# A change to a kernel

A Trainium2 kernel in Tile. Each change is traced through the code before it is run; then its result is given, and at the end why.

## The kernel

This version passes the check below. Parts that the changes do not touch are left out, as marked.

~~~python
import math
from contextlib import ExitStack
import concourse.bass as bass
import concourse.tile as tile
from concourse import bass_isa, mybir
from concourse.masks import make_identity
from concourse._compat import with_exitstack
F32 = mybir.dt.float32
BF16 = mybir.dt.bfloat16
FP8 = mybir.dt.float8e4
I32 = mybir.dt.int32
AF = mybir.ActivationFunctionType
ALU = mybir.AluOpType
AX = mybir.AxisListType
PSUM = bass.MemoryType.PSUM
P = 128
D = 256
S = 64
TG = 4
NTOK = TG * P
# ... lines 21 to 25 left out
class Linear:
# ... lines 27 to 31 left out
        self.bias = new([D], BF16, "l2_fb")
        dec.load(self.bias, dec.ins["l2_fb"].broadcast_to([P, D]))
        col = dec.small(1, "wmax", bufs=1)
        nc.vector.tensor_reduce(col, w, AX.XY, ALU.max, apply_absolute_value=True)
        self.ws, rws = self.all_max(col, "w")
        self.wq = new([2, D], FP8, "wq")
        nc.vector.tensor_scalar(self.wq, w, rws, None, ALU.mult, saturate=False)
# ... lines 39 to 57 left out
    def parts(self, g, pool, bank):
        nc, dec = self.nc, self.dec
        x, st = dec.X[g], {}
        def turn():
            st["ps"] = [dec.transpose4([x[:, t, c * P : (c + 1) * P] for t in range(TG)], "xt") for c in range(2)]
        def quantized():
            st["xq"] = pool.tile([P, 2, NTOK], FP8, tag="xq8", name="xq8", bufs=1)
            for c in range(2):
                nc.vector.tensor_scalar(st["xq"][:, c, :], st["ps"][c], self.rxs, None, ALU.mult, saturate=False)
        def tiles(t0):
            ps = bank("o8").rearrange("p (t d) -> p t d", t=2)
            for i in range(2):
                at = (t0 + i) * P
# ... lines 71 to 78 left out
        ends = dec.normalized_parts(x, x)
        return [turn, quantized, lambda: tiles(0), lambda: tiles(2), *ends]
class L1Ffn:
    EPS = 1e-8
    def __init__(self, dec, shared):
        self.dec, self.nc, self.shared, self.state = dec, dec.nc, shared, {}
        self.ident = shared.tile([P, P], BF16, tag="ident", name="ident")
        self.nc.vector.tensor_copy(self.ident, dec.ident)
    def load(self):
        dec, names = self.dec, ("l1_wg", "l1_wu", "l1_wd")
        self.raw = [dec.weight(name) for name in names]
        both = dec.ring.tile([P, 2, WCOLS], BF16, tag="w", name="l1_signs")
        self.out = [both[:, 0], both[:, 1], self.raw[2]]
        self.signs = []
        for w, out, name in zip(self.raw, self.out, names):
            n = dec.ins[name].shape[1]
            dec.load(w.rearrange("p (c n) -> p c n", n=n), dec.ins[name].rearrange("(c p) n -> p c n", p=P))
            self.signs.append(out.rearrange("p (c n) -> p c n", n=n))
# ... lines 97 to 108 left out
    def quantize(self, g, pool=None):
# ... lines 110 to 114 left out
        st = {}
# ... lines 116 to 136 left out
    def turn(self, g, banks, row_banks, pool=None):
        nc, dec, pool = self.nc, self.dec, pool or self.shared
        xq, am = self.state[g]
        flat = lambda ps: ps if len(ps.shape) == 2 else ps.rearrange("p i n -> p (i n)")
        ps = flat(banks).bitcast(BF16).rearrange("p (c n) -> p c n", c=2)
        for c in range(2):
            for t in range(TG):
                nc.tensor.transpose(ps[:, c, t * P : (t + 1) * P], xq[:, t, c * P : (c + 1) * P], self.ident)
        xt = pool.tile([P, 2, NTOK], BF16, tag="xt", name="xt")
        nc.scalar.copy(xt, ps)
        ps = flat(row_banks)
        for t in range(TG):
            nc.tensor.matmul(
                ps[:, t * P : (t + 1) * P], am[:, t : t + 1].broadcast_to([P, P]), dec.ident, start=True, stop=True
            )
        rows = pool.tile([P, NTOK], F32, tag="rows", name="rows")
        nc.scalar.copy(rows, ps)
        self.state[g] = xt, rows, am
class Decoder:
    def __init__(self, ctx, tc, ins, out):
        self.ctx, self.tc, self.nc = ctx, tc, tc.nc
        self.ins, self.out = ins, out
        self.n_groups = ins["x"].shape[0] // NTOK
        self.turn = 0
    def pool(self, ctx, name, bufs=2, **kw):
        return ctx.enter_context(self.tc.tile_pool(name=name, bufs=bufs, **kw))
    def copy(self, out, in_):
        self.turn ^= 1
        if self.turn:
            self.nc.scalar.copy(out, in_)
        else:
            self.nc.vector.tensor_copy(out, in_)
    def bank(self, name, tag="mm", bufs=4):
        return self.psum.tile([P, 512], F32, tag=tag, name=name, bufs=bufs)
    def small(self, n, tag, bufs=6):
        return self.smallp.tile([P, n], F32, tag=tag, name=tag, bufs=bufs)
    def rsqrt(self, out, in_, scale, eps):
        nc = self.nc
        nc.vector.tensor_scalar(out, in_, scale, eps, ALU.mult, ALU.add)
        n = out.shape[-1]
        nc.gpsimd.tensor_tensor(out, out, self.neg_half[:, :n], ALU.pow)
    def transpose4(self, in_blocks, name):
        ps = self.bank(name, tag="tr", bufs=2)
# ... lines 180 to 182 left out
    def transposed(self, src, pool, tag, bufs=None):
        xt = pool.tile([P, 2, NTOK], F32, tag=tag, name=tag, bufs=bufs)
# ... lines 185 to 188 left out
    def mean_rstd(self, src, n_tiles, eps):
        nc = self.nc
        n = src.shape[-1]
        parts = (n + 511) // 512
        st = self.smallp.tile([P, n_tiles, 6 * parts], F32, tag="bnst", name="bnst", bufs=4)
        mv = self.smallp.tile([P, n_tiles, 2], F32, tag="bnmv", name="bnmv", bufs=4)
# ... lines 195 to 200 left out
        rstd = self.small(n_tiles, "rstd", bufs=4)
        self.rsqrt(rstd, mv[:, :, 1], 1.0, eps)
        return mv, rstd
    def layernorm(self, out, z, eps=1e-5):
        mv, rstd = self.mean_rstd(z, TG, eps)
# ... lines 206 to 212 left out
    def normalized_parts(self, out, z):
        nc, st = self.nc, {}
        def statistics():
            mv, rstd = self.mean_rstd(z, TG, 1e-5)
            st["mv"], st["rstd"] = mv, rstd
        def apply():
            nb = self.small(TG, "nmr", bufs=4)
            rstd = st["rstd"]
            nc.vector.scalar_tensor_tensor(nb, st["mv"][:, :, 0], -1.0, rstd, ALU.mult, ALU.mult)
            for t in range(TG):
                nc.scalar.activation(
                    out[:, t, :], z[:, t, :], AF.Identity, bias=nb[:, t : t + 1], scale=rstd[:, t : t + 1]
                )
        return [statistics, apply]
    def softmax_rows(self, p, scores, n, scale, sums):
        nc = self.nc
        nb = self.small(n, "nb", bufs=8)
        nc.vector.tensor_reduce(nb, scores, AX.X, ALU.max, negate=True)
        if scale != 1.0:
            nc.vector.tensor_scalar_mul(nb, nb, scale)
        for i in range(n):
            nc.scalar.activation(
# ... lines 235 to 237 left out
                bias=nb[:, i : i + 1],
                scale=scale,
                accum_out=sums[:, i : i + 1],
            )
    def pipeline(self, items, stages):
        state = {}
# ... lines 244 to 250 left out
    def weight(self, name, dtype=F32):
        return self.ring.tile([P, WCOLS], dtype, tag="w", name=name)
    def load(self, out, in_):
        self.nc.sync.dma_start(out=out, in_=in_)
# ... lines 255 to 266 left out
    def add_row(self, ps, row, start=False, stop=True):
        self.nc.tensor.matmul(ps, self.ones_row, row, start=start, stop=stop)
    def run(self, layers):
        tc, nc, ctx = self.tc, self.nc, self.ctx
        self.const = self.pool(ctx, "const", 1)
        self.smallp = self.pool(ctx, "small", 4)
        self.xpool = self.pool(ctx, "xpool", 1)
        self.ring = self.pool(ctx, "ring", 8)
        self.X, self.CT, self.l3_rows = [], [], []
        for g in range(self.n_groups):
            xg = self.xpool.tile([P, TG, D], F32, tag=f"x{g}", name=f"x{g}")
            self.load(xg, self.ins["x"][g * NTOK : (g + 1) * NTOK, :].rearrange("(t p) d -> p t d", p=P))
            self.X.append(xg)
# ... lines 280 to 282 left out
        for g in range(self.n_groups):
            ct = self.xpool.tile([P, 2, NTOK], F32, tag=f"ct{g}", name=f"ct{g}")
            self.load(
                ct, self.ins["ctxT"][:, g * NTOK : (g + 1) * NTOK].rearrange("(c p) n -> p c n", p=P)
            )
            self.CT.append(ct)
# ... lines 289 to 292 left out
        for n in layers:
            with ExitStack() as lctx:
                self.psum = self.pool(lctx, f"psum{n}", 2, space=PSUM, reuse_waits="tile")
                steps[n](lctx)
        for g in range(self.n_groups):
            for t in range(TG):
                at = g * NTOK + t * P
                nc.sync.dma_start(out=self.out[at : at + P, :], in_=self.X[g][:, t, :])
    def constants(self):
# ... lines 302 to 314 left out
        self.same = new(P, "same")
        nc.gpsimd.memset(self.same, NEG)
        for b in range(2):
            nc.gpsimd.memset(self.same[b * S : (b + 1) * S, b * S : (b + 1) * S], 0.0)
# ... lines 319 to 323 left out
        for b in range(2):
            nc.gpsimd.memset(self.tri[b * S : (b + 1) * S, b * S : (b + 1) * S], 1.0)
        keep(self.tri, [[1, P]], 0, -1, 0.0)
        self.causal64 = new(S, "causal64")
        nc.gpsimd.memset(self.causal64, 0.0)
        for b in range(2):
            keep(self.causal64[b * S : (b + 1) * S, :], [[-1, S]], 0, 1, NEG)
        self.in16 = new(8, "in16")
        nc.gpsimd.memset(self.in16, 1.0)
        keep(self.in16, [[-16, 8]], 0, 1, 0.0)
        keep(self.in16, [[16, 8]], 15, -1, 0.0)
        self.in8 = new(4, "in8")
        nc.gpsimd.memset(self.in8, 1.0)
        for r in range(4):
# ... lines 338 to 343 stand in the diff
        self.l0w = [
            w[:, a : a + n].rearrange("p (c n) -> p c n", c=2)
            for a, n in ((0, 256), (256, 32), (288, 512), (800, 512))
        ]
        for t, name in zip(self.l0w, ("l0_kw", "l0_vw", "l0_qw", "l0_ow")):
            self.load(t, ins[name].rearrange("(c p) n -> p c n", p=P))
        self.l0b = self.column("l0_kb"), self.column("l0_qb", 2), self.spread(self.const, "l0_vb", 16)
    def l0_attn(self, ctx):
        nc, ins = self.nc, self.ins
        wk8, wv, wq, wo = self.l0w
        kb, qb, vb = self.l0b
        wk = ctx.enter_context(self.tc.tile_pool(name="l0a", bufs=2, reuse_waits="tile"))
# ... lines 356 to 358 left out
        mask = wk.tile([P, 4, S], BF16, tag="mask", name="mask", bufs=1)
        nc.vector.tensor_copy(mask, self.causal64.unsqueeze(1).broadcast_to([P, 4, S]))
        pair, kbp = (wk.tile([P, 2], F32, tag=n, name=n, bufs=1) for n in ("pair", "kbp"))
        in16 = self.in16.rearrange("p (r i) -> p i r", i=2)
        nc.vector.tensor_reduce(pair, in16, AX.X, ALU.add)
        nc.vector.tensor_scalar(kbp, pair, kb, None, ALU.mult)
        half = lambda b: slice(b * S, (b + 1) * S)
        rows = lambda r: slice(32 * r, 32 * r + 32)
        wide = lambda a: a.unsqueeze(2).broadcast_to([P, 16, S])
        groups, state = {}, {}
        def prepare(g):
            xt = wk.tile([P, 2, NTOK], F32, tag="xt", name="xt", bufs=1)
# ... lines 371 to 373 left out
            xb = wk.tile([P, TG, D], F32, tag="xb", name="xb", bufs=2)
            z = wk.tile([P, TG, D], F32, tag="z", name="z", bufs=2)
            groups[g] = qT, kbd, vbd, xb, z
            def turn():
                for c in range(2):
                    ps = self.transpose4([self.X[g][:, t, c * P : (c + 1) * P] for t in range(TG)], "xt")
                    nc.scalar.copy(xt[:, c, :], ps)
# ... lines 381 to 385 left out
            def keys_values():
                ps = projected(lambda c: wk8[:, c, :])
                for i in range(2):
                    nc.scalar.activation(
                        kbd[:, i, :], ps, AF.Identity, bias=kbp[:, i : i + 1], scale=pair[:, i : i + 1]
# ... lines 391 to 401 left out
                nc.vector.tensor_tensor(v, psv, vb.unsqueeze(1).broadcast_to([P, TG, 16]), ALU.add)
                for b in range(2):
                    nc.sync.dma_start(out=vs[half(b)], in_=v[half(1 - b)])
                groups[g, "v"] = v, vs
            def queries(h):
                if h == 0:
                    nc.gpsimd.tensor_tensor(xb, self.X[g], ob.unsqueeze(1).broadcast_to([P, TG, D]), ALU.add)
                else:
                    v, vs = groups.pop((g, "v"))
                    for h2 in range(2):
                        for b in range(2):
                            nc.gpsimd.tensor_copy(
                                vbd[half(h2), :, b, 16 * h2 : 16 * h2 + 16], (v if b == h2 else vs)[half(h2)]
                            )
                ps = projected(lambda c: wq[:, c, h * P : (h + 1) * P])
                nc.scalar.activation(qT[:, h, :], ps, AF.Identity, bias=qb[:, h : h + 1])
            return [turn, keys_values, lambda: queries(0), lambda: queries(1)]
        def scores(g, t):
            qT, kbd = groups[g][:2]
            ps = self.psum.tile([P, 4, 512], F32, tag="s", name="s", bufs=1)[:, :, : 4 * S]
            for r in range(4):
                nc.tensor.matmul(ps[:, r, :], ident, mask.rearrange("p h k -> p (h k)"), start=True, stop=False)
            for h in range(2):
                for b in range(2):
                    at = t * P + b * S
                    for r in range(4):
                        nc.tensor.matmul(
                            ps[half(b), r, h * P : (h + 1) * P].rearrange("p (i k) -> p i k", i=2),
                            qT[rows(r), h, at : at + S], kbd[rows(r), :, at : at + S],
                            start=False, stop=h == 1,
                        )
            s4 = ps.rearrange("p r (i k) -> p r i k", k=S)
            s = wk.tile([P, 4, 4, S], F32, tag="s", name="s", bufs=4)
            mx = self.small(16, "mx16")
            mx4 = mx.rearrange("p (r i) -> p r i", r=4)
            nc.vector.tensor_reduce(mx4, s4, AX.X, ALU.max)
            nc.vector.tensor_tensor(s, s4, mx4.unsqueeze(3).broadcast_to([P, 4, 4, S]), ALU.subtract)
            return s
        def exponentials(s):
            nc.scalar.activation(s, s, AF.Exp, scale=0.25)
        def probabilities(s):
            s3 = s.rearrange("p r i k -> p (r i) k")
            sm = self.small(16, "sm16")
            nc.vector.tensor_reduce(sm, s3, AX.X, ALU.add)
            nc.vector.reciprocal(sm, sm)
            nc.gpsimd.tensor_tensor(s3, s3, wide(sm), ALU.mult)
        def turned(s):
            pts = []
            for h in range(2):
                ps = self.transpose4(
                    [s[:, r, 2 * h : 2 * h + 2, :].rearrange("p i k -> p (i k)") for r in range(4)], "pt"
                )
                pt = wk.tile([P, 4, P], F32, tag="pt", name="pt", bufs=4)
                nc.scalar.copy(pt.rearrange("p j q -> p (j q)"), ps)
                pts.append(pt)
            return pts
        def values(g, t, pts):
            vbd = groups[g][2]
            pso = self.bank("ot", tag="ot", bufs=1)
            for h in range(2):
                for b in range(2):
                    for j in range(4):
                        nc.tensor.matmul(
                            pso[32 * j : 32 * j + 32, h * P + b * S : h * P + (b + 1) * S],
                            vbd[:, t, b, :], pts[h][:, j, half(b)], start=True, stop=True,
                        )
            ot = wk.tile([P, 2, P], F32, tag="ot", name="ot")
            nc.scalar.copy(ot.rearrange("p h q -> p (h q)"), pso[:, : 2 * P])
            return ot
        def output(g, t, ot):
            ps = self.bank("o", tag="acc", bufs=1)
            for h in range(2):
                nc.tensor.matmul(ps[:, :D], ot[:, h, :], wo[:, h, :], start=h == 0, stop=h == 1)
# ... lines 475 to 530 stand in the diff
        if g % 2 == 0:
            self.cn = self.weight("cn").rearrange("p (g t d) -> p g t d", g=2, t=TG)
        cn = self.cn[:, g % 2]
        self.load(cn, self.ins["ctx"][g * NTOK : (g + 1) * NTOK, :].rearrange("(t p) d -> p t d", p=P))
        return cn
    def l0_both(self, ctx):
        nc, ins = self.nc, self.ins
# ... lines 538 to 546 stand in the diff
            ("l0_wu", "l0_su", HID, 2),
            ("l0_wd", "l0_sd", D, HC),
        ):
            sc = self.spread(wk, sc_name, n)
            raw = self.weight(name, I32)
            full = ins[name].shape[0] // P
            r3 = raw[:, : parts * n].rearrange("p (c n) -> p c n", c=parts)
            w3 = raw.bitcast(F32)[:, : parts * n].rearrange("p (c n) -> p c n", c=parts)
            self.load(r3[:, :full, :], ins[name][: full * P, :].rearrange("(c p) n -> p c n", p=P))
            blocks = [(slice(0, P), c) for c in range(full)]
            if full < parts:
                rest = slice(0, ins[name].shape[0] - full * P)
                self.load(r3[rest, full, :], ins[name][full * P :, :])
                blocks.append((rest, full))
            for rows, c in blocks:
                nc.vector.scalar_tensor_tensor(
                    w3[rows, c, :], r3[rows, c, :], -128.0, sc[rows], ALU.add, ALU.mult
                )
# ... lines 565 to 638 stand in the diff
            n = min(P, HID - h0)
            pg, pu = self.bank("gate", tag="gu", bufs=3), self.bank("up", tag="gu", bufs=3)
            for ps, w in ((pg, wg), (pu, wu)):
                for c in range(2):
                    nc.tensor.matmul(ps[:n], w[:, c, h0 : h0 + n], xt[:, c, :], start=c == 0, stop=c == 1)
            h = wk.tile([P, NTOK], F32, tag="hid", name="hid", bufs=4)
            nc.scalar.activation(h[:n], pg[:n], AF.Silu)
            nc.vector.tensor_tensor(h[:n], h[:n], pu[:n], ALU.mult)
            state[g, "h", i] = h, n
        def down(g, i):
            h, n = state.pop((g, "h", i))
            if i == 0:
                state[g, "acc"] = [
                    self.psum.tile([P, 2, D], F32, tag="acc", name="acc", bufs=2) for _ in range(2)
                ]
            for t in range(TG):
                nc.tensor.matmul(
                    state[g, "acc"][t // 2][:, t % 2, :], h[:n, t * P : (t + 1) * P], wd[:n, i, :],
                    start=i == 0 and t % 2 == 0, stop=i == HC - 1, skip_group_check=True,
                )
            if i < HC - 1:
                return
# ... lines 661 to 674 stand in the diff
                if behind:
                    behind()
                if u - 1 in at:
# ... lines 678 to 713 stand in the diff
        nc.vector.tensor_copy(ident, self.ident)
        mask = wk.tile([P, TG, P], BF16, tag="mask", name="mask", bufs=1)
        nc.vector.tensor_copy(mask, self.same.unsqueeze(1).broadcast_to([P, TG, P]))
        flat = lambda a: a.rearrange("p t n -> p (t n)")
        state = {}
        def ring(name):
            return self.bank(name, tag="tr", bufs=3)
        def rows_turned(g):
            xt = wk.tile([P, 2, NTOK], F32, tag="xt", name="xt")
            for c, copy in enumerate((nc.scalar.copy, nc.vector.tensor_copy)):
# ... lines 724 to 726 left out
                copy(xt[:, c, :], ps)
            xb = wk.tile([P, TG, D], F32, tag="xb", name="xb", bufs=3)
            nc.gpsimd.tensor_tensor(xb, self.X[g], bo.unsqueeze(1).broadcast_to([P, TG, D]), ALU.add)
            state[g] = xt, xb
        def keys_values(g):
            xt, xb = state[g]
            out = []
            for name, w_, b_ in (("kT", wkk, bk), ("vT", wvv, bv)):
# ... lines 735 to 738 left out
                nc.scalar.activation(t_, ps, AF.Identity, bias=b_)
                out.append(t_)
            state[g] = *out, xb
        def scores(g):
            kT, vT, xb = state[g]
            ps = self.bank("s", tag="s", bufs=1)
            for t in range(TG):
                cols = slice(t * P, (t + 1) * P)
                nc.tensor.matmul(
                    ps[:, cols], vT[:, cols], kT[:, cols], start=t == 0, stop=False, skip_group_check=True
                )
            nc.tensor.matmul(ps, ident, flat(mask), start=False, stop=True, skip_group_check=True)
            s, sm = wk.tile([P, TG, P], F32, tag="s", name="s"), self.small(TG, "sm4")
            self.softmax_rows(s, ps.rearrange("p (t i) -> p t i", t=TG), TG, 1.0 / DH, sm)
            nc.vector.reciprocal(sm, sm)
            ps = ring("v")
            for t in range(TG):
                nc.tensor.transpose(ps[:, t * P : (t + 1) * P], vT[:, t * P : (t + 1) * P], self.ident)
            v = wk.tile([P, TG, DH], F32, tag="v", name="v")
            nc.scalar.copy(flat(v), ps)
            state[g] = s, sm, v, xb
        def turned(g):
            ps = ring("pt")
            for t in range(TG):
                nc.tensor.transpose(ps[:, t * P : (t + 1) * P], state[g][0][:, t, :], self.ident)
            pt = wk.tile([P, TG, P], F32, tag="pt", name="pt")
            nc.vector.tensor_copy(flat(pt), ps)
            return pt
        def values(g, pt):
            v, ps = state[g][2], ring("ot")
            for t in range(TG):
                nc.tensor.matmul(ps[:, t * P : (t + 1) * P], v[:, t, :], pt[:, t, :], start=True, stop=True)
            ot = wk.tile([P, NTOK], F32, tag="ot", name="ot")
            nc.scalar.copy(ot, ps)
            return ot
        def output(g, ot):
            _, sm, _, xb = state.pop(g)
            z = wk.tile([P, TG, D], F32, tag="z", name="z")
            for t in range(TG):
                if t % 2 == 0:
                    ps = self.psum.tile([P, 2, D], F32, tag="acc", name="o", bufs=2)
                nc.tensor.matmul(ps[:, t % 2, :], ot[:, t * P : (t + 1) * P], wo, start=True, stop=True)
# ... lines 781 to 785 left out
        with self.tc.manual_schedule(engines={mybir.EngineType.PE}):
            for i in range(n + 2):
                if i < n:
                    rows_turned(i)
                if i >= 2:
                    pt = turned(i - 2)
# ... lines 792 to 797 left out
    def l1_both(self, ctx):
        shared = self.pool(ctx, "l1b", 1)
        later, first = [], L1Ffn(self, shared)
        for body in (self.l1_xattn, self.l1_ffn):
            with ExitStack() as part:
                self.psum = self.pool(part, "psum_" + body.__name__, 2, space=PSUM, reuse_waits="tile")
                body(part, shared, later, first)
    def l1_xattn(self, ctx, shared, later, first):
        nc, ins = self.nc, self.ins
        wk = self.pool(ctx, "l1x", 2)
        bank = lambda name: self.psum.tile([P, 2, D], F32, tag="b", name=name, bufs=8)
        gamma = self.spread(self.const, "l1_gamma", 1)
        scale = 1.0 / math.sqrt(8.0)
        NB = 4
        both = [self.weight(f"l1x{i}").rearrange("p (i j c) -> p i j c", i=2, j=4) for i in range(NB)]
        xr, cr = [w[:, 0] for w in both], [w[:, 1] for w in both]
        vt = [wk.tile([P, 2, 16, 32], F32, tag=f"vt{i}", name="vt", bufs=1) for i in range(2)]
# ... lines 815 to 831 left out
        state = {}
        def load(g, t):
            i = (g * TG + t) % NB
            if t == 0:
                nc.sync.dma_start(out=xd[g].rearrange("(t p) d -> p t d", p=P), in_=self.X[g])
            for r in range(4):
                rows = slice(t * P + 32 * r, t * P + 32 * r + 32)
                part = slice(32 * r, 32 * r + 8)
                self.load(
                    cr[i][part],
                    ins["ctx"][g * NTOK + rows.start : g * NTOK + rows.stop, :].rearrange("(j d) c -> d j c", d=8),
                )
                self.load(xr[i][part], xd[g][rows, :].rearrange("(j d) c -> d j c", d=8))
            self.load(xr[i][8:P:32].rearrange("r j q -> r (j q)"), none)
# ... lines 846 to 882 left out
        def values(g, t):
            v = vt[t % 2]
            src = self.CT[g][:, :, t * P : (t + 1) * P].rearrange("p c (h d) -> p c h d", d=8)
            for c in range(2):
                nc.gpsimd.tensor_copy(v[:, c, :, :8], src[:, c])
# ... lines 888 to 900 left out
        def store(i):
# ... lines 902 to 911 left out
            if t == TG - 1:
                sm = shared.tile([NH, D], F32, tag="sm", name="sm", bufs=2)
# ... lines 914 to 918 left out
        NH = 16 * TG
# ... lines 920 to 934 left out
        def normalized(g):
            z = state.pop((g, "z"))
            mv, rstd = self.mean_rstd(z, TG, 1e-5)
# ... lines 938 to 941 left out
        tiles = [(g, t) for g in range(self.n_groups) for t in range(TG)]
# ... lines 943 to 946 left out
        before, turn, wait, units = None, None, 0, 0
        first.load()
        ahead = first.weights() + first.quantize(0) + [lambda: first.turn(0, bank("xt"), bank("rows"))]
        with self.tc.manual_schedule(engines=engines):
            for step in range(n + 2):
# ... lines 952 to 970 left out
                turn = new
# ... lines 972 to 974 left out
    def quantized_rows(self, out, src, n_tiles, n, eps, work, levels):
        nc = self.nc
        mv, rstd = self.mean_rstd(src, n_tiles, eps)
# ... lines 978 to 982 left out
        nc.vector.tensor_reduce(am, work, AX.X, ALU.max, apply_absolute_value=True)
# ... lines 984 to 986 left out
        for t in range(n_tiles):
            w, st, rt = work[:, t, :], s[:, t : t + 1], am[:, t : t + 1]
# ... lines 989 to 995 left out
    def l1_ffn(self, ctx, shared, later, first):
        nc = self.nc
        HC = 8
        wk = ctx.enter_context(self.tc.tile_pool(name="l1f", bufs=2, reuse_waits="tile"))
        wg, wu, wd = first.signs
        state = first.state
# ... lines 1002 to 1012 left out
        def down(g, i):
            h = state.pop((g, i))
            if i == 0:
                state[g, "acc"] = [
                    self.psum.tile([P, 2, D], F32, tag="acc", name="acc", bufs=2) for _ in range(2)
# ... lines 1018 to 1032 left out
        with self.tc.manual_schedule(engines={mybir.EngineType.PE}):
            units = [(g, i) for g in range(self.n_groups) for i in range(HC)]
            parts, wait = [], 0
# ... lines 1036 to 1053 left out
    def l2_l3(self, ctx):
        shared = self.pool(ctx, "l2s", 1)
        linear = Linear(self, shared)
        for body in (self.l2_mix, self.l3_attn):
            with ExitStack() as part:
                self.psum = self.pool(part, "psum_" + body.__name__, 2, space=PSUM, reuse_waits="tile")
                body(part, linear)
    def l2_mix(self, ctx, linear):
        nc, ins = self.nc, self.ins
        EPS, HC, NB = 1.1920929e-07, 8, NTOK // S
        wk = self.pool(ctx, "l2m", 2)
# ... lines 1065 to 1080 left out
        state = {}
        def bank(name):
            return self.bank(name, tag="a", bufs=3)
        def turned(src, out, c):
            ps = bank("tr")
            for t in range(TG):
                nc.tensor.transpose(ps[:, t * P : (t + 1) * P], src[:, t, c * P : (c + 1) * P], self.ident)
            nc.scalar.copy(out, ps)
# ... lines 1089 to 1097 left out
            xt = wk.tile([P, 2, NTOK], F32, tag="xt", name="xt")
# ... lines 1099 to 1154 left out
                    self.psum.tile([P, 2, D], F32, tag="acc", name="acc", bufs=2) for _ in range(2)
# ... lines 1156 to 1199 left out
                def sums(c=c, e=e, ev=ev, pq=pq):
                    nc.vector.tensor_tensor(
                        ev, e[:, 2:4, :], v[:, c, :].unsqueeze(1).broadcast_to([P, 2, NTOK]), ALU.mult
                    )
                    nc.gpsimd.memset(pq[:, :, 0:1], 0.0)
                    for i, add in enumerate((ev[:, 1, :], e[:, 3, :])):
                        nc.vector.tensor_tensor_scan(pq[:, i, 1:], e[:, 1, :], add, 0.0, ALU.mult, ALU.add)
# ... lines 1207 to 1212 left out
                def divided(c=c, pq=pq):
                    nc.vector.reciprocal(pq[:, 1, :NTOK], pq[:, 1, :NTOK])
                    nc.vector.tensor_tensor(y[:, c, :], pq[:, 0, :NTOK], pq[:, 1, :NTOK], ALU.mult)
# ... lines 1216 to 1271 left out
    def heads_transposed(self, wk, src, tag, scale=None, bufs=2):
        ps = self.transpose4([src[:, h, :] for h in range(4)], tag)
# ... lines 1274 to 1281 left out
    def project(self, ps, lhs, w, cols, bias=None):
# ... lines 1283 to 1288 left out
        ps = self.bank("s")
# ... lines 1290 to 1296 left out
        sm = self.small(4, "smh")
# ... lines 1298 to 1302 left out
        pt = self.heads_transposed(wk, s, "pt")
        ps = self.bank("pv")
# ... lines 1305 to 1335 left out
        half = lambda b: slice(b * S, (b + 1) * S)
# ... lines 1337 to 1342 left out
        bias = pool.tile([P, 16, S], F32, tag="bias", name="bias", bufs=1)
# ... lines 1344 to 1349 left out
    def l3_attn(self, ctx, linear):
        nc = self.nc
        EPS = 1e-5
        wk = ctx.enter_context(self.tc.tile_pool(name="l3a", bufs=2, reuse_waits="tile"))
        wq, wkk, wp, wv = (self.big_weight(n) for n in ("l3a_wq", "l3a_wk", "l3a_wproj", "l3a_wv"))
# ... lines 1355 to 1357 left out
        half = lambda b: slice(b * S, (b + 1) * S)
        wide = lambda a, n: a.unsqueeze(2).broadcast_to([P, a.shape[1], n])
        steps = [(g, t, hb) for g in range(self.n_groups) for t in range(TG) for hb in range(2)]
        xts, zs, state, accs = {}, {}, {}, {}
# ... lines 1362 to 1395 left out
        def turn(i, u):
            qT = self.heads_transposed(wk, state.pop((i, "q", u)), "qT", bufs=3)
            kT = self.heads_transposed(wk, state.pop((i, "k", u)), "kT", both, bufs=3)
            state[i, "T", u] = qT, kT
# ... lines 1400 to 1419 left out
        def turned(i):
            s = state[i, "s"][0]
            ps = self.transpose4([s[:, 2 * j : 2 * j + 2, :].rearrange("p h k -> p (h k)") for j in range(4)], "pt")
            pt = wk.tile([P, 4, P], F32, tag="pt", name="pt")
            self.copy(pt.rearrange("p j q -> p (j q)"), ps)
            state[i, "pt"] = pt
# ... lines 1426 to 1524 left out
    def l3_xattn(self, ctx):
        nc, ins = self.nc, self.ins
        EPS = 1e-6
        wk = self.pool(ctx, "l3x", 2)
# ... lines 1529 to 1532 left out
        wo = self.big_weight("l3x_wo")
# ... lines 1534 to 1543 left out
        half = lambda b: slice(b * S, (b + 1) * S)
        steps = [(g, t, hb) for g in range(self.n_groups) for t in range(TG) for hb in range(2)]
        xts, zs, tiles, state = {}, {}, {}, {}
# ... lines 1547 to 1602 left out
        def turned(s):
            ps = self.transpose4([s[:, 2 * j : 2 * j + 2, :].rearrange("p h k -> p (h k)") for j in range(4)], "pt")
            pt = wk.tile([P, 4, P], F32, tag="pt", name="pt")
            self.copy(pt.rearrange("p j q -> p (j q)"), ps)
            return pt
        def values(g, t, hb, pt):
            _, v, vs = tiles[g, t]
            pss = [self.bank("y", tag="y", bufs=2) for _ in range(2)]
            for u in range(2):
                for b in range(2):
                    for h2 in range(2):
                        out = pss[h2].rearrange("p (u j b q) -> p u j b q", u=2, j=2, b=2)
                        nc.tensor.matmul(
                            out[:, u, :, b, :], (v if b == h2 else vs)[half(h2), 2 * hb + u, :],
                            pt[half(h2), 2 * u : 2 * u + 2, half(b)], start=True, stop=True,
                        )
            yts = []
            for h2 in range(2):
                yt = wk.tile([P, 4, P], F32, tag="yt", name="yt", bufs=4)
                self.copy(yt.rearrange("p j q -> p (j q)"), pss[h2])
                yts.append(yt)
            return yts
        def output(g, t, hb, yts):
            if hb == 0:
                tiles[g, t, "acc"] = self.bank("acc", tag="acc", bufs=1)
            acc = tiles[g, t, "acc"]
# ... lines 1629 to 1672 left out
        nc, ins = self.nc, self.ins
# ... lines 1674 to 1677 left out
        nc.vector.tensor_reduce(col, w, AX.X, ALU.add, apply_absolute_value=True)
# ... lines 1679 to 1690 left out
        nc, st = self.nc, {}
# ... lines 1692 to 1710 left out
        half = (n + 1) // 2
# ... lines 1712 to 1722 left out
        wk = self.pool(ctx, "l3f", 2)
        groups, state = {}, {}
        def turn(g):
            xt = wk.tile([P, 2, NTOK], F32, tag="xt", name="xt")
            for c in range(2):
                ps = self.transpose4([self.l3_rows[g][:, t, c * P : (c + 1) * P] for t in range(TG)], "xt")
                nc.scalar.copy(xt[:, c, :], ps)
            groups[g] = xt
# ... lines 1731 to 1745 left out
        def turned(h):
            ht = wk.tile([P, 8, P], F32, tag="ht", name="ht")
            for i in range(2):
                ps = self.transpose4([h[:, 0, (4 * i + j) * P : (4 * i + j + 1) * P] for j in range(4)], "ht")
                nc.scalar.copy(ht[:, 4 * i : 4 * i + 4, :].rearrange("p j t -> p (j t)"), ps)
            return ht
# ... lines 1752 to 1760 left out
        tiles = [(g, t) for g in range(self.n_groups) for t in range(TG)]
# ... lines 1762 to 1854 left out
    arrays, ins = {}, {}
# ... lines 1856 to 1858 left out
        ins[name] = nc.dram_tensor(f"in_{name}", a.shape, mybir.dt.from_np(a.dtype), kind="ExternalInput").ap()
# ... lines 1860 to 1864 left out
~~~

## The check

Each version is built for the chip and then run in the instruction-level simulator with its race detector on. The run must end, and the outputs must be finite and agree with the reference within bounds. A version can fail by a data race, a semaphore race, a deadlock, NaN or inf, wrong values, a read of memory that it has not written, or a refusal by the build. The simulator fills memory that was never written with NaN and refuses most reads of bytes that still belong to an earlier tile. Tile gives a tile its slot at its first write; tiles of one tag take their slots in the order in which the code first writes them, while other ready work may be reordered; a deadlock over slots is found when the kernel is built.

## Change 1, to the kernel above

~~~diff
--- before.py
+++ after.py
@@ -338,6 +338,74 @@
             rows = self.in8[r * 32 : (r + 1) * 32, :]
             keep(rows, [[-8, 4]], 0, 1, 0.0)
             keep(rows, [[8, 4]], 7, -1, 0.0)
+    def tile_sum(self, state, g, t, z, a, b):
+        nc = self.nc
+        if t == 0:
+            state[g, "mv"] = self.smallp.tile([P, TG, 2], F32, tag="bnmv", name="bnmv", bufs=4)
+        st = self.smallp.tile([P, 6], F32, tag="bnst1", name="bnst1", bufs=4)
+        nc.vector.tensor_tensor(z[:, t, :], a, b, ALU.add)
+        nc.vector.bn_stats(st, z[:, t, :])
+        nc.vector.bn_aggr(state[g, "mv"][:, t, :], st)
+    def group_end(self, state, g, x, z, parts=1):
+        nc, mv = self.nc, state.pop((g, "mv"))
+        rstd, nb = self.small(TG, "rstd", bufs=4), self.small(TG, "nmr", bufs=4)
+        self.rsqrt(rstd, mv[:, :, 1], 1.0, 1e-5)
+        def apply(ts):
+            if ts[0] == 0:
+                nc.vector.scalar_tensor_tensor(nb, mv[:, :, 0], -1.0, rstd, ALU.mult, ALU.mult)
+            for i in ts:
+                nc.scalar.activation(
+                    x[:, i, :], z[:, i, :], AF.Identity, bias=nb[:, i : i + 1], scale=rstd[:, i : i + 1]
+                )
+        n = TG // parts
+        return [lambda i=i: apply(range(i * n, i * n + n)) for i in range(parts)]
+    def channel_attention(self, state, p_tile, vt_tile, z_tile, s_banks, o_bank):
+        nc = self.nc
+        half = lambda b: slice(b * S, (b + 1) * S)
+        scale = 1.0 / 16.0
+        def scores(g, t):
+            x, cn = self.X[g], self.cns[g]
+            if t == 0:
+                state[g, "z"] = z_tile()
+            ps = s_banks()
+            for e in range(2):
+                for b in range(2):
+                    nc.tensor.matmul(
+                        ps[:, b, e, :], cn[half(b), t, e * P : (e + 1) * P], x[half(b), t, :], start=True, stop=True
+                    )
+            nb, sm = self.small(4, "nb4"), self.small(4, "sm4x")
+            nc.vector.tensor_reduce(nb, ps, AX.X, ALU.max, negate=True)
+            nc.vector.tensor_scalar_mul(nb, nb, scale)
+            p = p_tile()
+            for b in range(2):
+                for e in range(2):
+                    i = 2 * b + e
+                    nc.scalar.activation(
+                        p[:, b, e, :], ps[:, b, e, :], AF.Exp, bias=nb[:, i : i + 1], scale=scale,
+                        accum_out=sm[:, i : i + 1],
+                    )
+            state[g, t] = p, sm
+        def divided(g, t):
+            p, sm = state[g, t]
+            nc.vector.reciprocal(sm, sm)
+            vt = vt_tile()
+            src = self.CT[g][:, :, t * P : (t + 1) * P].rearrange("p e (b s) -> p b e s", b=2)
+            sums = sm.rearrange("p (b e) -> p b e", b=2)
+            for b in range(2):
+                nc.gpsimd.tensor_tensor(
+                    vt[:, b], src[:, b], sums[:, b].unsqueeze(2).broadcast_to([P, 2, S]), ALU.mult
+                )
+            state[g, t] = p, vt
+        def values(g, t):
+            p, vt = state.pop((g, t))
+            ps = o_bank()
+            for e in range(2):
+                for b in range(2):
+                    nc.tensor.matmul(ps[half(b), :D], vt[:, b, e, :], p[:, b, e, :], start=e == 0, stop=e == 1)
+            z = state[g, "z"]
+            self.tile_sum(state, g, t, z, ps[:, :D], self.X[g][:, t, :])
+            return self.group_end(state, g, self.X[g], state.pop((g, "z"))) if t == TG - 1 else []
+        return scores, divided, values
     def l0_weights(self):
         ins = self.ins
         w = self.weight("l0a")
@@ -475,56 +543,58 @@
             return ps
         def ended(g, t, ps):
             xb, z = groups[g][3:]
-            if t == 0:
-                groups[g, "mv"] = self.smallp.tile([P, TG, 2], F32, tag="bnmv", name="bnmv", bufs=4)
-            mv = groups[g, "mv"]
-            st = self.smallp.tile([P, 6], F32, tag="bnst1", name="bnst1", bufs=4)
-            nc.vector.tensor_tensor(z[:, t, :], ps[:, :D], xb[:, t, :], ALU.add)
-            nc.vector.bn_stats(st, z[:, t, :])
-            nc.vector.bn_aggr(mv[:, t, :], st)
-            if t < TG - 1:
-                return
-            rstd, nb = self.small(TG, "rstd", bufs=4), self.small(TG, "nmr", bufs=4)
-            self.rsqrt(rstd, mv[:, :, 1], 1.0, 1e-5)
-            def shifts():
-                nc.vector.scalar_tensor_tensor(nb, mv[:, :, 0], -1.0, rstd, ALU.mult, ALU.mult)
-            def apply(t0):
-                for i in (t0, t0 + 1):
-                    nc.scalar.activation(
-                        self.X[g][:, i, :], z[:, i, :], AF.Identity, bias=nb[:, i : i + 1], scale=rstd[:, i : i + 1]
-                    )
-            ends.extend([shifts, lambda: apply(0), lambda: apply(2)])
+            self.tile_sum(groups, g, t, z, ps[:, :D], xb[:, t, :])
+            if t == TG - 1:
+                ends.extend(self.group_end(groups, g, self.X[g], z, 2))
         ends = []
         tiles = [(g, t) for g in range(self.n_groups) for t in range(TG)]
         n = len(tiles)
+        four = lambda a: a.rearrange("p r i k -> p (r i k)").rearrange("p (b e d) -> p b e d", b=2, e=2)
+        self.cns = [self.context(g) for g in range(self.n_groups)]
+        next_scores, next_divided, next_values = self.channel_attention(
+            {},
+            lambda: four(wk.tile([P, 4, 4, S], F32, tag="s", name="s", bufs=4)),
+            lambda: wk.tile([P, 4, P], F32, tag="pt", name="pt", bufs=4)[:, :2].rearrange("p b (e s) -> p b e s", e=2),
+            lambda: wk.tile([P, TG, D], F32, tag="z", name="z", bufs=2),
+            lambda: self.psum.tile([P, 4, 512], F32, tag="s", name="s", bufs=1)[:, :2].rearrange(
+                "p b (e d) -> p b e d", e=2
+            ),
+            lambda: self.bank("o", tag="acc", bufs=1),
+        )
         E = mybir.EngineType
         with self.tc.manual_schedule(engines={E.PE, E.Activation, E.DVE, E.Pool}):
             for part in prepare(0):
                 part()
             parts = []
-            for i in range(n + 4):
+            for i in range(n + TG + 2):
                 behind = ends.pop(0) if ends else None
-                if i >= 4:
+                if 4 <= i <= n + 3:
                     ended(*tiles[i - 4], state.pop((i - 4, "ps")))
                 if i < n:
                     g, t = tiles[i]
                     if t == 0 and g + 1 < self.n_groups:
                         parts = prepare(g + 1)
                     state[i, "s"] = scores(g, t)
+                elif i < n + TG:
+                    next_scores(0, i - n)
                 if 1 <= i <= n:
                     probabilities(state[i - 1, "s"])
+                elif n < i <= n + TG:
+                    next_divided(0, i - n - 1)
                 if 3 <= i <= n + 2:
                     state[i - 3, "o"] = values(*tiles[i - 3], state.pop((i - 3, "pt")))
+                if 2 <= i <= n + 1:
+                    state[i - 2, "pt"] = turned(state.pop((i - 2, "s")))
                 if parts:
                     parts.pop(0)()
                 if i < n:
                     exponentials(state[i, "s"])
-                if 2 <= i <= n + 1:
-                    state[i - 2, "pt"] = turned(state.pop((i - 2, "s")))
                 if behind:
                     behind()
                 if 3 <= i <= n + 2:
                     state[i - 3, "ps"] = output(*tiles[i - 3], state.pop((i - 3, "o")))
+                if i >= n + 2:
+                    ends.extend(next_values(0, i - n - 2))
             for part in ends:
                 part()
     def context(self, g):
@@ -538,9 +608,6 @@
         HID = 704
         HC = (HID + P - 1) // P
         wk = ctx.enter_context(self.tc.tile_pool(name="l0b", bufs=2, reuse_waits="tile"))
-        cns = [self.context(g) for g in range(self.n_groups)]
-        half = lambda b: slice(b * S, (b + 1) * S)
-        scale = 1.0 / 16.0
         ws = []
         for name, sc_name, n, parts in (
             ("l0_wg", "l0_sg", HID, 2),
@@ -565,74 +632,21 @@
             ws.append(w3)
         wg, wu, wd = ws
         state, ends = {}, []
-        def ended(g, z):
-            mv = state.pop((g, "mv"))
-            rstd, nb = self.small(TG, "rstd", bufs=4), self.small(TG, "nmr", bufs=4)
-            self.rsqrt(rstd, mv[:, :, 1], 1.0, 1e-5)
-            def apply():
-                nc.vector.scalar_tensor_tensor(nb, mv[:, :, 0], -1.0, rstd, ALU.mult, ALU.mult)
-                for i in range(TG):
-                    nc.scalar.activation(
-                        self.X[g][:, i, :], z[:, i, :], AF.Identity, bias=nb[:, i : i + 1], scale=rstd[:, i : i + 1]
-                    )
-            ends.append(apply)
-        def sums(g, t, z, ps):
-            if t == 0:
-                state[g, "mv"] = self.smallp.tile([P, TG, 2], F32, tag="bnmv", name="bnmv", bufs=4)
-            st = self.smallp.tile([P, 6], F32, tag="bnst1", name="bnst1", bufs=4)
-            nc.vector.tensor_tensor(z[:, t, :], ps, self.X[g][:, t, :], ALU.add)
-            nc.vector.bn_stats(st, z[:, t, :])
-            nc.vector.bn_aggr(state[g, "mv"][:, t, :], st)
-        def scores(g, t):
-            x, cn = self.X[g], cns[g]
-            if t == 0:
-                state[g, "z"] = wk.tile([P, TG, D], F32, tag="z", name="z", bufs=3)
-            ps = self.psum.tile([P, 2, 2, D], F32, tag="s", name="s", bufs=1)
-            for e in range(2):
-                for b in range(2):
-                    nc.tensor.matmul(
-                        ps[:, b, e, :], cn[half(b), t, e * P : (e + 1) * P], x[half(b), t, :], start=True, stop=True
-                    )
-            nb, sm = self.small(4, "nb4"), self.small(4, "sm4x")
-            nc.vector.tensor_reduce(nb, ps, AX.X, ALU.max, negate=True)
-            nc.vector.tensor_scalar_mul(nb, nb, scale)
-            p = wk.tile([P, 2, 2, D], F32, tag="p", name="p", bufs=3)
-            for b in range(2):
-                for e in range(2):
-                    i = 2 * b + e
-                    nc.scalar.activation(
-                        p[:, b, e, :], ps[:, b, e, :], AF.Exp, bias=nb[:, i : i + 1], scale=scale,
-                        accum_out=sm[:, i : i + 1],
-                    )
-            state[g, t] = p, sm
-        def divided(g, t):
-            p, sm = state[g, t]
-            nc.vector.reciprocal(sm, sm)
-            vt = wk.tile([P, 2, 2, S], F32, tag="vt", name="vt", bufs=3)
-            src = self.CT[g][:, :, t * P : (t + 1) * P].rearrange("p e (b s) -> p b e s", b=2)
-            sums_ = sm.rearrange("p (b e) -> p b e", b=2)
-            for b in range(2):
-                nc.gpsimd.tensor_tensor(
-                    vt[:, b], src[:, b], sums_[:, b].unsqueeze(2).broadcast_to([P, 2, S]), ALU.mult
-                )
-            state[g, t] = p, vt
-        def values(g, t):
-            p, vt = state.pop((g, t))
-            ps = self.bank("o", tag="o", bufs=1)
-            for e in range(2):
-                for b in range(2):
-                    nc.tensor.matmul(ps[half(b), :D], vt[:, b, e, :], p[:, b, e, :], start=e == 0, stop=e == 1)
-            z = state[g, "z"]
-            sums(g, t, z, ps[:, :D])
-            if t == TG - 1:
-                ended(g, state.pop((g, "z")))
+        scores, divided, values = self.channel_attention(
+            state,
+            lambda: wk.tile([P, 2, 2, D], F32, tag="p", name="p", bufs=3),
+            lambda: wk.tile([P, 2, 2, S], F32, tag="vt", name="vt", bufs=3),
+            lambda: wk.tile([P, TG, D], F32, tag="z", name="z", bufs=3),
+            lambda: self.psum.tile([P, 2, 2, D], F32, tag="s", name="s", bufs=1),
+            lambda: self.bank("o", tag="o", bufs=1),
+        )
         def turn(g):
             xt = wk.tile([P, 2, NTOK], F32, tag="xt", name="xt")
-            for c, copy in enumerate((nc.scalar.copy, nc.vector.tensor_copy)):
+            for c in range(2):
                 ps = self.bank("xt", tag="gu", bufs=3)
                 for t in range(TG):
                     nc.tensor.transpose(ps[:, t * P : (t + 1) * P], self.X[g][:, t, c * P : (c + 1) * P], self.ident)
-                copy(xt[:, c, :], ps)
+                nc.vector.tensor_copy(xt[:, c, :], ps)
             state[g, "xt"] = xt
         def hidden(g, i):
             xt, h0 = state[g, "xt"], i * P
@@ -661,14 +675,15 @@
             acc = state.pop((g, "acc"))
             z = wk.tile([P, TG, D], F32, tag="z", name="z", bufs=3)
             for t in range(TG):
-                sums(g, t, z, acc[t // 2][:, t % 2, :])
-            ended(g, z)
-        tiles = [(g, t) for g in range(self.n_groups) for t in range(TG)]
+                self.tile_sum(state, (g, 1), t, z, acc[t // 2][:, t % 2, :], self.X[g][:, t, :])
+            ends.extend(self.group_end(state, (g, 1), self.X[g], z))
         units = [(g, i) for g in range(self.n_groups) for i in range(HC)]
-        at = {HC * (g - 1) + t - 2: (g, t) for g, t in tiles}
+        at = {HC * (g - 1) + t - (1 if g == 1 else 2): (g, t) for g in range(1, self.n_groups) for t in range(TG)}
+        self.l1_weights()
         E = mybir.EngineType
         with self.tc.manual_schedule(engines={E.PE, E.Activation, E.DVE, E.Pool}):
-            for u in range(min(at), len(units) + 2):
+            turn(0)
+            for u in range(-1, len(units) + 2):
                 behind = ends.pop(0) if ends else None
                 if 0 <= u < len(units):
                     hidden(*units[u])
@@ -678,36 +693,42 @@
                     divided(*at[u - 1])
                 if u in at:
                     scores(*at[u])
+                if u >= 0 and (u + 1) % HC == 0 and (u + 1) // HC < self.n_groups:
+                    turn((u + 1) // HC)
                 if u >= 2:
                     down(*units[u - 2])
                 if u - 2 in at:
-                    values(*at[u - 2])
-                if (u + 1) % HC == 0 and (u + 1) // HC < self.n_groups:
-                    turn((u + 1) // HC)
+                    ends.extend(values(*at[u - 2]))
+                if u in (HC * 6, HC * 6 + 3):
+                    self.l1_output_weight(u == HC * 6)
             for part in ends:
                 part()
+    def l1_weights(self):
+        ins, DH = self.ins, 128
+        w = self.weight("l1a")
+        wkk = w[:, 0:256].rearrange("p (c n) -> p c n", c=2)
+        wvv = w[:, 256:512].rearrange("p (c n) -> p c n", c=2)
+        self.load(wkk, ins["l1_wk"].rearrange("(c p) n -> p c n", p=P))
+        self.load(wvv, ins["l1_wv"].rearrange("(c p) n -> p c n", p=P))
+        raw = []
+        for i in range(2):
+            r = self.weight(f"l1_wo{i}").rearrange("p (h n) -> p h n", h=8)
+            self.load(r, ins["l1_wo"][i * 8 * DH : (i + 1) * 8 * DH, :].rearrange("(h p) n -> p h n", p=P))
+            raw.append(r.rearrange("p h n -> p n h"))
+        self.l1w = wkk, wvv, w[:, 512:768], w[:, 768:1024], raw
+    def l1_output_weight(self, first):
+        nc = self.nc
+        wo, half, raw = self.l1w[2:]
+        if first:
+            nc.vector.tensor_reduce(wo, raw[0], AX.X, ALU.add)
+        else:
+            nc.vector.tensor_reduce(half, raw[1], AX.X, ALU.add)
+            nc.vector.tensor_tensor(wo, wo, half, ALU.add)
     def l1_attn(self, ctx):
         nc, ins = self.nc, self.ins
         DH = 128
         wk = self.pool(ctx, "l1a", 2)
-        w = self.weight("l1a")
-        wkk = w[:, 0:256].rearrange("p (c n) -> p c n", c=2)
-        wvv = w[:, 256:512].rearrange("p (c n) -> p c n", c=2)
-        wo = w[:, 512:768]
-        self.load(wkk, ins["l1_wk"].rearrange("(c p) n -> p c n", p=P))
-        self.load(wvv, ins["l1_wv"].rearrange("(c p) n -> p c n", p=P))
-        raw = []
-        for i in range(2):
-            r = self.weight(f"l1_wo{i}")
-            self.load(
-                r.rearrange("p (h n) -> p h n", h=8),
-                ins["l1_wo"][i * 8 * DH : (i + 1) * 8 * DH, :].rearrange("(h p) n -> p h n", p=P),
-            )
-            raw.append(r)
-        half = w[:, 768:1024]
-        nc.vector.tensor_reduce(wo, raw[0].rearrange("p (h n) -> p n h", h=8), AX.X, ALU.add)
-        nc.vector.tensor_reduce(half, raw[1].rearrange("p (h n) -> p n h", h=8), AX.X, ALU.add)
-        nc.vector.tensor_tensor(wo, wo, half, ALU.add)
+        wkk, wvv, wo = self.l1w[:3]
         bk, bv = self.column("l1_bk"), self.column("l1_bv_col")
         bo = self.spread(self.const, "l1_bo", D)
         ident = wk.tile([P, P], BF16, tag="ident", name="ident", bufs=1)
~~~

### Trace

1. Hunks in order.
- H1: new helpers `tile_sum`, `group_end`, `channel_attention`; tags `bnmv`, `bnst1`, `rstd`, `nmr`, `nb4`, `sm4x`; reads `self.cns`, `self.CT`, `self.X`.
- H2a: `ended` in `l0_attn` uses the helpers; a group end yields 2 parts instead of 3.
- H2b: `self.cns` is loaded in `l0_attn` (ring tag `w`). Group 0's channel attention runs at the tail on SBUF tags `s` (4), `pt` (4), `z` (2) and PSUM tags `s` (1), `acc` (1). The loop runs to `n + TG + 2`; `turned` moves ahead of `exponentials`.
- H3: `l0_both` loses `cns`, `half`, `scale`.
- H4: `l0_both` takes the helpers; both copies of `turn` go to VectorE.
- H5: the FFN end uses key `(g, 1)`; `at` starts at group 1; `l1_weights()`, then `turn(0)`; the loop starts at -1.
- H6: `turn` moves ahead of `down` and `values`; `l1_output_weight` runs at `u` = 36 and 39; `l1_weights` takes three ring tiles; `l1_attn` reads `self.l1w`.

2. Constants. `HID = 704`, so `HC = (704 + 127) // 128 = 6`. With G groups, `n = 4G` and `len(units) = 6G`. G is `ins["x"].shape[0] // NTOK`, and that shape is not printed. `u == 39` needs `6G + 2 > 39`, so G ≥ 7; below that `wo` is never written before `l1_attn` reads it. The printed lines do not settle G, so this stays open.

3. Tail of `l0_attn`: is `X[0]` final for `next_scores(0, 0)` at `i = n`? Group 0 ends at `i = 7` and its parts pop at 8 and 9, before `n` for G ≥ 3. The last group ends at `i = n + 3`, and its parts pop at `n + 4` and `n + 5`. `next_values(0, t)` runs at `i = n + 2 + t`; t = 3 falls on `n + 5`, the last trip. Its single part is run by `for part in ends`. No `apply` is lost, and `apply` with `ts[0] == 0` writes `nb` before the second part reads it.

4. SBUF tag `s`, 4 slots. `four` flattens 4·4·64 = 1024 = 2·2·256 columns. At `i = n + 1` the live tiles are `s[n-1]` (read by `turned` that trip), `p0` and `p1`. At `n + 2`: `p0..p2`, with `p0` freed by `next_values(0, 0)`. At `n + 3`: `p1..p3`. The peak is 3.

5. Tag `pt`, 4 slots. At `n + 1`, `vt0` is taken while both `pt` of tile n-2 are live: 3. `values(n-2)` frees two, then `turned(n-1)` takes two: 3. At `n + 2`, `vt1` makes 4: `vt0`, `vt1` and two `pt`. `values(n-1)` frees two. The tag is exactly full and nothing waits. `[:, :2]` gives `[P, 2, 128]`, split to `[P, 2, 2, 64]` as `divided` needs.

6. Tag `z`, 2 slots. `z_tile()` is called at `i = n`, but the first write is `tile_sum` in `next_values(0, 0)` at the end of `n + 2`. `z` of group G-2 ends at `i = n - 1` and is last read by the parts at `n` and `n + 1`. Its slot is free, with `z[G-1]` in the other.

7. PSUM tag `acc`, 1 slot. At `n + 2`, `ended(n-2)` frees it, and `output(n-1)` allocates "o" and writes it. The result waits in `state[n-1, "ps"]`; its only reader is `ended(*tiles[i - 4], ...)` at `i = n + 3`. In the same trip `n + 2`, `if i >= n + 2: ends.extend(next_values(0, 0))` calls `o_bank()`, which is `self.bank("o", tag="acc", bufs=1)`. Its matmuls need the one slot, which is freed only by the VectorE add of `ended(n-1)`, a trip later in the code.

8. Does that close a cycle? The block is under `manual_schedule(engines={E.PE, E.Activation, E.DVE, E.Pool})`, which the staged loop uses to keep these engines in code order. VectorE's order around this point:
- (a) end of trip `n + 2`: `nc.vector.tensor_tensor(z[:, t, :], a, b, ALU.add)` for channel tile 0, reading the new `acc` tile;
- (b) start of trip `n + 3`: the same add in `ended(n-1)`, reading the old `acc` tile.

The Trainium skill, page "PSUM — Partial Sum Buffer", states that the VectorE queue is strict FIFO. So (b) sits behind (a), (a) waits on the matmuls of `next_values(0, 0)`, those wait on the `acc` slot, and the slot waits on (b). In the old loop each `output` was preceded in its own trip by the `ended` of the previous tile, so one slot sufficed. This call has no such line in front of it. The cycle does not depend on G. Only a scheduler free to lift (b) above (a) would break it, and VectorE is named in the manual set.

9. PSUM tag `s` at the tail. `[:, :2]` of `[P, 4, 512]` places b = 0 and b = 1 in separate banks, so the two row tiles `half(b)` do not share one. In `values`, both b write the same bank on partitions 0–63 and 64–127, which are different quadrants, so each `start=e == 0` clears only its own bits.

10. `l0_both` indices. For g = 1, `at` has keys -1, 0, 1, 2; for g = 2, keys 4..7. `values(1, 3)` runs at `u = 4`, its part pops at 5, and `turn(1)` follows later in `u = 5`. `down(0, 5)` at `u = 7` queues a part that pops at 8. `values(2, 3)` runs at 9, pops at 10, and `turn(2)` comes at 11. So each `turn` reads a normalized `X[g]`. Key `((g, 1), "mv")` differs from `(g, "mv")` and from `(g, t)`. VectorE may read PSUM in the moved copy.

11. Ring `w`, 8 slots. If G = 8, `l0_attn` holds `l0a` plus 4 `cn` tiles: 5. `l0_both` holds 4 `cn`, 3 FFN weights and `l1a`: 8. `l1_wo0` then waits for `cn` of groups 0–1 (freed near `u = 2`) and `l1_wo1` for groups 2–3. Both are freed before `u = 36`, by work that needs no later load. No cycle is visible here, and it lies after the point in step 8.

12. Weighing. The `acc` cycle of steps 7–8 comes from slots and program order, holds for any group count, and is found when the kernel is built, ahead of any simulated read. The possible unwritten `wo` of step 2 rests on an unseen shape and would be met only at run time. The forecast is a deadlock over the single `acc` slot, between `output(n-1)` and `next_values(0, 0)`.

Verdict before the run: it deadlocks (chance of passing: 8 in 100).

### Result

The version deadlocked.

~~~text
DeadlockException: Deadlock detected!
Tile o_2951 (needed by I-2952, InstMatmult from kernel.py::404) is waiting for a slot of tag 'acc' of pool 'psum0' (bufs=1); all of that tag's slots are held by o_2948.
Tile l1_wo0_3067 (needed by I-3068, InstDMACopy from kernel.py::254) is waiting for a slot of tag 'w' of pool 'ring' (bufs=8); all of that tag's slots are held by cn_171, cn_174, cn_177, cn_180, l0_wd_3055, l0_wg_3043, l0_wu_3049, l1a_3064.
If the tiles on a line above must be live at the same time, raise bufs= for their tag or give some of them another tag.
  line 1882, in kernel: with tile.TileContext(nc) as tc:
~~~

## Trying a fix

Steps 7 and 8 found this: `o_2948` is the tile of `output(n-1)`, and `o_2951` is that of `next_values(0, 0)`. The `l1_wo0_3067` line is downstream, since `cn_171` awaits later scores. The repair below lets the first channel tile finish with `acc` before `output(n-1)` fills it.

~~~diff
--- before.py
+++ after.py
@@ -592,8 +592,8 @@
                 if behind:
                     behind()
+                if i >= n + 2:
+                    ends.extend(next_values(0, i - n - 2))
                 if 3 <= i <= n + 2:
                     state[i - 3, "ps"] = output(*tiles[i - 3], state.pop((i - 3, "o")))
-                if i >= n + 2:
-                    ends.extend(next_values(0, i - n - 2))
             for part in ends:
                 part()
~~~

In trip n + 2, `ended` frees `acc`, the channel tile fills and drains it, and `output(n-1)` takes it next; `ended(n-1)` drains it in trip n + 3 before the next channel tile. The `s`, `pt` and `z` counts stay within 4, 4 and 2. The ring needs `cn` slots that later scores free. The remaining risk is a second fault in the moved weights or left-out lines, which looks small. Chance of passing: 87 in 100.

The patched version passed the check.

The run confirms that the patched order builds and passes, though it was not run on a chip. The patch cures the fault by swapping two calls and keeps the whole change. It gives up one overlap: the matmuls of `output(n-1)` now wait until VectorE has read channel tile 0 from the shared slot. No other printed place needs the same mend.

## Why change 1 failed

With a one-slot tag, the last reader of the holding tile must not wait, directly or through its engine's order, on the next tile's first write. The rule comes from the code, the message and the order that `manual_schedule` keeps. Before the change, `ended` drained the previous tile ahead of `output` in every trip that had one, and `output` was the tag's only writer in the printed lines of `l0_attn`; the body of `projected` is left out.

On a chip. The build stops while the instructions are being ordered, so no program exists and nothing reaches a chip.

The trace in hindsight. Steps 7 and 8 decided it. One clause of step 2 is false: with 6 groups the loop still reaches `u == 36`, so `wo` would be written with half of its sum, not left unwritten; it is never written only with 5 groups or fewer. This does not touch the result.

Step 2 left the group count open on an unprinted shape. Four `cn` tiles in the message, at two groups each, give 7 or 8 groups, so `u == 39` is reached. Step 11 assumed 8 groups; its eight holders match the message's list, and the patched version, which leaves the ring alone, shows that this wait is no cycle of its own. Step 8 rested on `manual_schedule` keeping code order, which the printed lines do not define; the deadlock agrees with it, and so does the pass after nothing but the order of two calls was changed.

To carry over. When a new stage borrows a `bufs=1` tag inside a manually scheduled pipeline loop, check trip by trip that the last reader of the tile holding the slot does not wait on the new tile's first write, either through its data or because an engine runs it, or something it needs, after an instruction that needs the new tile.
